# A change to a kernel

A Trainium2 kernel in Tile. Each change is traced through the code before it is run; then its result is given, and at the end why.

## The inputs

The reference program's inputs, by name, type and shape:

~~~text
x: float32 [8, 256, 512]
ctx_2048: float32 [8, 256, 512]
g_xattn: float32 [2]
g_ffn: float32 [2]
L0_xattn_w: float32 [512]
L0_xattn_u: float32 [512]
L0_ffn_W1: float32 [2048, 512]
L0_ffn_W2: float32 [512, 2048]
L0_ffn_W3: float32 [2048, 512]
L1_xattn_time_decay: float32 [512]
L1_xattn_time_first: float32 [512]
L1_ffn_gate_w: float32 [8, 512]
L1_ffn_w1: float32 [8, 1024, 512]
L1_ffn_w2: float32 [8, 512, 1024]
L1_ffn_w3: float32 [8, 1024, 512]
~~~

## The kernel

This version passes the check below.

~~~python
from contextlib import ExitStack
import concourse.bass as bass
import concourse.tile as tile
from concourse import mybir
from concourse._compat import with_exitstack
from concourse.masks import make_identity
FP = mybir.dt.float32
U32 = mybir.dt.uint32
I32 = mybir.dt.int32
AF = mybir.ActivationFunctionType
ALU = mybir.AluOpType
AX = mybir.AxisListType
PSUM = bass.MemoryType.PSUM
DRAM = bass.MemoryType.DRAM
P = 128
T = 256
NS = 8
NT = NS * T
NB = T // P
D = 512
DC = D // P
TG = 512
NG = 4
H0 = 2048
HH = 1024
KC = HH // P
NE = 8
EPS = 1e-5
NEG = -1e38
JITTER2 = 0.02
MOST = 69.0
PARTS = ((0, 256), (256, 336))
CAP = 592
BLOCKS = -(-CAP // P)
EARLY = (6, 7)
ROW = D + 4
NOBODY = 60000.0
@with_exitstack
def flamingo_kernel(
    ctx: ExitStack,
    tc: tile.TileContext,
    xT: bass.AP,
    ctxT: bass.AP,
    g_xattn: bass.AP,
    g_ffn: bass.AP,
    w0: bass.AP,
    u0: bass.AP,
    W1T: bass.AP,
    W2T: bass.AP,
    W3T: bass.AP,
    td1: bass.AP,
    tf1: bass.AP,
    gateT: bass.AP,
    w1T: bass.AP,
    w2T: bass.AP,
    w3T: bass.AP,
    had: bass.AP,
    out: bass.AP,
):
    nc = tc.nc
    const = ctx.enter_context(tc.tile_pool(name="const", bufs=1))
    wts = ctx.enter_context(tc.tile_pool(name="wts", bufs=2))
    work = ctx.enter_context(tc.tile_pool(name="work", bufs=2))
    small = ctx.enter_context(tc.tile_pool(name="small", bufs=2))
    dram = ctx.enter_context(tc.tile_pool(name="dram", bufs=1, space=DRAM))
    ps_gl = ctx.enter_context(tc.tile_pool(name="ps_gl", bufs=3, space=PSUM))
    ps_o = ctx.enter_context(tc.tile_pool(name="ps_o", bufs=3, space=PSUM))
    ps_st = ctx.enter_context(tc.tile_pool(name="ps_st", bufs=2, space=PSUM))
    def v4(name):
        return work.tile([P, DC, T], FP, tag="v4", name=name, bufs=11)
    def u2(shape, name):
        return work.tile(shape, FP, tag="u2", name=name, bufs=16)
    def h1(width, name):
        return work.tile([P, width], FP, tag="h1", name=name, bufs=17)
    def flat(ap):
        return ap.rearrange("p a t -> p (a t)")
    queue = dram.tile([NE * NT, ROW], FP, name="queue")
    x_in = xT.rearrange("(c p) t -> p c t", p=P)
    ctx_in = ctxT.rearrange("(c p) t -> p c t", p=P)
    x = {}
    def load_x(s):
        x[s] = v4(f"x{s}")
        nc.sync.dma_start(out=x[s], in_=x_in[:, :, s * T : (s + 1) * T])
    def load_ctx(l, s):
        t = v4(f"c{l}_{s}")
        nc.sync.dma_start(out=t, in_=ctx_in[:, :, s * T : (s + 1) * T])
        return t
    def load_w13(src1, src3, name):
        a = wts.tile([P, DC, HH], FP, tag="w1", name=f"w1_{name}")
        b = wts.tile([P, DC, HH], FP, tag="w3", name=f"w3_{name}")
        nc.sync.dma_start(out=a, in_=src1.rearrange("(c p) h -> p c h", p=P))
        nc.sync.dma_start(out=b, in_=src3.rearrange("(c p) h -> p c h", p=P))
        return a, b
    def load_w2(src, name):
        a = wts.tile([P, KC, D], FP, tag="w2", name=f"w2_{name}")
        nc.sync.dma_start(out=a, in_=src.rearrange("(k p) d -> p k d", p=P))
        return a
    def load_const(src, shape, name):
        t = const.tile(shape, FP, tag=name, name=name)
        nc.scalar.dma_start(out=t, in_=src)
        return t
    load_x(0)
    first_ctx = load_ctx(0, 0)
    w2h = [wts.tile([P, KC, D], FP, tag="w2", name=f"w2_{n}") for n in "ab"]
    turned = dram.tile([H0, D], FP, name="turned")
    def by_kj(ap, i):
        return ap.rearrange("(k j i) d -> i k j d", j=8, i=16)[i]
    for i in range(16):
        nc.sync.dma_start(out=w2h[i // KC][:, i % KC, :], in_=by_kj(W2T, i))
    wcol = [load_const(w0, [P, DC], "w0c"), load_const(td1, [P, DC], "w1c")]
    ucol = [load_const(u0, [P, DC], "u0c"), load_const(tf1, [P, DC], "u1c")]
    tgx = load_const(g_xattn.partition_broadcast(P), [P, 2], "tgx")
    tgf = load_const(g_ffn.partition_broadcast(P), [P, 2], "tgf")
    hadm = load_const(had, [P, P], "hadm")
    gate = load_const(gateT, [P, DC, NE], "gate")
    w13 = [load_w13(W1T[:, :HH], W3T[:, :HH], "a")]
    def constant(shape, name, dt=FP):
        return const.tile(shape, dt, tag=name, name=name)
    mean_m = constant([P, P], "mean_m")
    nc.vector.memset(mean_m, 1.0 / D)
    ones = constant([P, P], "ones")
    nc.vector.memset(ones, 1.0)
    mhalf = constant([P, 1], "mhalf")
    nc.vector.memset(mhalf, -0.5)
    ident = constant([P, P], "ident")
    make_identity(nc, ident)
    before = constant([P, P], "before")
    nc.gpsimd.affine_select(
        out=before, in_=ones, compare_op=ALU.is_gt, fill=0.0, base=0,
        pattern=[[1, P]], channel_multiplier=-1,
    )
    rank = constant([P, NE], "rank")
    home = constant([P, NE], "home")
    for e in range(NE):
        nc.vector.memset(rank[:, e : e + 1], float(NE - e))
        nc.vector.memset(home[:, e : e + 1], float(e * NT))
    token_i = constant([P, NT // P], "token_i", I32)
    nc.gpsimd.iota(token_i, pattern=[[P, NT // P]], base=0, channel_multiplier=1)
    token = constant([P, NT // P], "token")
    nc.vector.tensor_copy(token, token_i)
    taken = constant([P, NB, NE], "taken")
    nc.vector.memset(taken, 0.0)
    empty = constant([P, 1, ROW], "empty")
    nc.gpsimd.memset(empty[:, :, :D], 0.0)
    nc.gpsimd.memset(empty[:, :, D:], NOBODY)
    def clear_queues():
        for e in range(NE):
            nc.sync.dma_start(
                out=queue[e * NT : e * NT + BLOCKS * P, :].rearrange("(b p) d -> p b d", p=P),
                in_=empty.to_broadcast([P, BLOCKS, ROW]),
            )
            yield
    had16 = constant([P, P], "had16")
    nc.vector.tensor_tensor(had16, hadm, hadm[:, 112:113].to_broadcast([P, P]), ALU.mult)
    for base, sign in ((0, 1), (15, -1)):
        nc.gpsimd.affine_select(
            out=had16, in_=had16, compare_op=ALU.is_ge, fill=0.0, base=base,
            pattern=[[-16 * sign, 8], [0, 16]], channel_multiplier=sign,
        )
    gate_ps = ps_st.tile([P, NE], FP, tag="st", name="gate_mean")
    for c in range(DC):
        nc.tensor.matmul(gate_ps, lhsT=mean_m, rhs=gate[:, c, :], start=(c == 0), stop=(c == DC - 1))
    for c in range(DC):
        nc.vector.tensor_tensor(gate[:, c, :], gate[:, c, :], gate_ps, ALU.subtract)
    nc.scalar.activation(tgx, tgx, AF.Tanh)
    nc.scalar.activation(tgf, tgf, AF.Tanh)
    tgf_half = constant([P, 1], "tgf_half")
    nc.vector.tensor_scalar(tgf_half, tgf[:, 1:2], 0.5, None, ALU.mult)
    nc.scalar.activation(wcol[1], wcol[1], AF.Exp)
    nc.vector.tensor_scalar(wcol[1], wcol[1], -1.0, None, ALU.mult)
    decay = constant([P, DC], "decay")
    nc.scalar.activation(decay, wcol[1], AF.Exp)
    less = constant([P, DC], "less")
    nc.vector.tensor_scalar(less, ucol[1], -1.0, 0.0, ALU.mult, ALU.min)
    more_u = constant([P, DC], "more_u")
    nc.vector.tensor_scalar(more_u, ucol[1], 0.0, None, ALU.min)
    nw0 = constant([P, DC], "nw0")
    nc.vector.tensor_scalar(nw0, wcol[0], -1.0, None, ALU.mult)
    def layernorm(src, dst, name):
        s2 = u2([P, 2, T], f"s2_{name}")
        s1 = h1(T, f"s1_{name}")
        nc.vector.tensor_tensor(s2, src[:, 0:2, :], src[:, 2:4, :], ALU.add)
        nc.vector.tensor_tensor(s1, s2[:, 0, :], s2[:, 1, :], ALU.add)
        yield
        mean = ps_st.tile([P, 1, T], FP, tag="st", name=f"mean_{name}")
        nc.tensor.matmul(mean[:, 0, :], lhsT=mean_m, rhs=s1, start=True, stop=True)
        nc.vector.tensor_tensor(dst, src, mean.to_broadcast([P, DC, T]), ALU.subtract)
        yield
        sq = v4(f"sq_{name}")
        nc.scalar.activation(sq, dst, AF.Square)
        q2 = u2([P, 2, T], f"q2_{name}")
        q1 = h1(T, f"q1_{name}")
        nc.vector.tensor_tensor(q2, sq[:, 0:2, :], sq[:, 2:4, :], ALU.add)
        nc.vector.tensor_tensor(q1, q2[:, 0, :], q2[:, 1, :], ALU.add)
        yield
        var = ps_st.tile([P, NB], FP, tag="st", name=f"var_{name}")
        for b in range(NB):
            nc.tensor.matmul(
                var[:, b : b + 1], lhsT=q1[:, b * P : (b + 1) * P], rhs=mean_m[:, 0:1], start=True, stop=True
            )
        rs = small.tile([P, NB], FP, tag="rs", name=f"rs_{name}", bufs=4)
        nc.vector.tensor_scalar(rs, var, EPS, None, ALU.add)
        nc.gpsimd.tensor_tensor(rs, rs, mhalf.to_broadcast([P, NB]), ALU.pow)
        yield
        rstd = ps_st.tile([P, 1, T], FP, tag="st", name=f"rstd_{name}")
        for b in range(NB):
            nc.tensor.transpose(rstd[:, 0, b * P : (b + 1) * P], rs[:, b : b + 1].to_broadcast([P, P]), ident)
        nc.vector.tensor_tensor(dst, dst, rstd.to_broadcast([P, DC, T]), ALU.mult)
        yield
    def wkv(l, s, cx=None):
        if cx is None:
            cx = load_ctx(l, s)
        k = v4(f"k{l}_{s}")
        yield from layernorm(x[s], k, f"k{l}_{s}")
        for hf in range(2):
            cs = slice(2 * hf, 2 * hf + 2)
            one = (decayed_max, bounded)[l]
            yield from one(f"{l}_{s}_{hf}", 2 * hf, k[:, cs, :], cx[:, cs, :], x[s][:, cs, :])
    def attend(l, num, den, xx):
        nc.vector.reciprocal(den, den)
        yield
        nc.vector.tensor_tensor(num, num, den, ALU.mult)
        nc.vector.scalar_tensor_tensor(xx, num, tgx[:, l : l + 1], xx, ALU.mult, ALU.add)
        yield
    def decayed_max(name, c0, kk, vv, xx):
        o, a2, e2, ev, p, q = (u2([P, 2, T + 1], f"{n}_{name}") for n in ("o", "a2", "e2", "ev", "p", "q"))
        dd = u2([P, 2, T], f"dd_{name}")
        nc.vector.memset(o[:, :, 0:1], NEG)
        for t in (a2, e2, ev):
            nc.vector.memset(t[:, :, 0:1], 0.0)
        for j in range(2):
            nc.vector.tensor_tensor_scan(
                o[:, j, 1:], wcol[0][:, c0 + j : c0 + j + 1].to_broadcast([P, T]), kk[:, j, :], NEG, ALU.add, ALU.max
            )
        nc.vector.tensor_tensor(dd, kk, o[:, :, :T], ALU.subtract)
        yield
        for j in range(2):
            c = c0 + j
            nc.scalar.activation(a2[:, j, 1:], dd[:, j, :], AF.Relu, bias=nw0[:, c : c + 1])
            nc.scalar.activation(e2[:, j, 1:], dd[:, j, :], AF.Relu, scale=-1.0, bias=wcol[0][:, c : c + 1])
        nc.scalar.activation(a2[:, :, 1:], a2[:, :, 1:], AF.Exp, scale=-1.0)
        nc.scalar.activation(e2[:, :, 1:], e2[:, :, 1:], AF.Exp, scale=-1.0)
        for j in range(2):
            c = c0 + j
            nc.vector.tensor_scalar(dd[:, j, :], dd[:, j, :], ucol[0][:, c : c + 1], MOST, ALU.add, ALU.min)
        nc.scalar.activation(dd, dd, AF.Exp)
        yield
        nc.vector.tensor_tensor(ev[:, :, 1:], e2[:, :, 1:], vv, ALU.mult)
        nc.vector.tensor_tensor_scan(flat(q), flat(a2), flat(e2), 0.0, ALU.mult, ALU.add)
        nc.vector.tensor_tensor_scan(flat(p), flat(a2), flat(ev), 0.0, ALU.mult, ALU.add)
        yield
        num, den = ev[:, :, :T], e2[:, :, :T]
        nc.vector.tensor_tensor(den, dd, q[:, :, :T], ALU.add)
        nc.vector.tensor_tensor(num, dd, vv, ALU.mult)
        nc.vector.tensor_tensor(num, num, p[:, :, :T], ALU.add)
        yield from attend(0, num, den, xx)
    def bounded(name, c0, kk, vv, xx):
        e1, e2, ev = (u2([P, 2, T], f"{n}_{name}") for n in ("e1", "e2", "ev"))
        p, q = (u2([P, 2, T + 1], f"{n}_{name}") for n in "pq")
        nc.vector.memset(q[:, :, 0:1], 1.0)
        nc.vector.tensor_copy(p[:, :, 0:1], vv[:, :, 0:1])
        for j in range(2):
            c = c0 + j
            nc.scalar.activation(e1[:, j, :], kk[:, j, :], AF.Exp, bias=less[:, c : c + 1])
            nc.scalar.activation(e2[:, j, :], kk[:, j, :], AF.Exp, bias=more_u[:, c : c + 1])
        yield
        nc.vector.tensor_tensor(ev, e1, vv, ALU.mult)
        for new, src in ((q, e1), (p, ev)):
            for j in range(2):
                c = c0 + j
                nc.vector.tensor_tensor_scan(
                    new[:, j, 1:], decay[:, c : c + 1].to_broadcast([P, T]), src[:, j, :], 0.0, ALU.mult, ALU.add
                )
        yield
        nc.vector.tensor_tensor(ev, e2, vv, ALU.mult)
        nc.vector.tensor_tensor(e2, e2, q[:, :, :T], ALU.add)
        nc.vector.tensor_tensor(ev, ev, p[:, :, :T], ALU.add)
        yield from attend(1, ev, e2, xx)
    def transform(mat, i, scale):
        w = w2h[i // KC][:, i % KC, :]
        ps = ps_o.tile([P, D], FP, tag="o", name=f"fw_{i}")
        nc.tensor.matmul(ps, lhsT=mat, rhs=w, start=True, stop=True)
        nc.scalar.activation(w, ps, AF.Copy, scale=scale)
    def fwht_kj():
        for i in range(16):
            transform(hadm, i, 1.0)
            if i % 4 == 3:
                lo = i - 3
                for m in range(lo, i + 1):
                    nc.sync.dma_start(out=by_kj(turned, m), in_=w2h[m // KC][:, m % KC, :])
            yield
    def fwht_i():
        for h in range(2):
            nc.sync.dma_start(
                out=w2h[h], in_=turned[h * HH : (h + 1) * HH, :].rearrange("(k p) d -> p k d", p=P)
            )
        yield
        for k in range(16):
            transform(had16, k, 0.5 / H0 ** 0.5)
            yield
    def dispatch(s):
        stats = small.tile([P, NB, 6], FP, tag="stats", name=f"stats_{s}")
        stat = small.tile([P, NB, 2], FP, tag="stat", name=f"stat_{s}")
        rs = small.tile([P, NB, 1], FP, tag="rs_t", name=f"rs_t_{s}")
        shift = small.tile([P, NB, 1], FP, tag="shift", name=f"shift_{s}")
        xts = []
        for b in range(NB):
            tp = ps_st.tile([P, D], FP, tag="st", name=f"xt_{s}_{b}")
            for c in range(DC):
                nc.tensor.transpose(tp[:, c * P : (c + 1) * P], x[s][:, c, b * P : (b + 1) * P], ident)
            xt = u2([P, D], f"xr_{s}_{b}")
            nc.scalar.copy(xt, tp)
            r0 = (s * NB + b) * P
            nc.sync.dma_start(out=out[r0 : r0 + P, :], in_=xt)
            nc.vector.bn_stats(stats[:, b, :], xt)
            nc.vector.bn_aggr(stat[:, b, :], stats[:, b, :])
            xts.append(xt)
            yield
        nc.vector.tensor_scalar(rs, stat[:, :, 1:2], EPS, None, ALU.add)
        nc.gpsimd.tensor_tensor(rs[:, :, 0], rs[:, :, 0], mhalf.to_broadcast([P, NB]), ALU.pow)
        lg_ps = ps_st.tile([P, NB, NE], FP, tag="st", name=f"lg_{s}")
        for b in range(NB):
            for c in range(DC):
                nc.tensor.matmul(
                    lg_ps[:, b, :],
                    lhsT=x[s][:, c, b * P : (b + 1) * P],
                    rhs=gate[:, c, :],
                    start=(c == 0),
                    stop=(c == DC - 1),
                )
        yield
        nc.vector.scalar_tensor_tensor(shift, stat[:, :, 0:1], -1.0, rs, ALU.mult, ALU.mult)
        def full(name):
            return small.tile([P, NB, NE], FP, tag=name, name=f"{name}_{s}")
        def col(name):
            return small.tile([P, NB, 1], FP, tag=name, name=f"{name}_{s}")
        def wide(t):
            return t.to_broadcast([P, NB, NE])
        def each(t):
            return t.rearrange("p (o e) -> p o e", o=1).to_broadcast([P, NB, NE])
        lg, ab, fac, df, pos, sel = (full(n) for n in ("lg", "ab", "fac", "df", "pos", "sel"))
        oh = [full("oh0"), full("oh1")]
        mx, sm = col("mx"), col("sm")
        meta = small.tile([P, NB, 4], FP, tag="meta", name=f"meta_{s}")
        nc.vector.tensor_copy(meta[:, :, 0], token[:, s * NB : (s + 1) * NB])
        nc.vector.tensor_tensor(lg, lg_ps, wide(rs), ALU.mult)
        nc.vector.scalar_tensor_tensor(ab, lg, -1.0, lg, ALU.mult, ALU.max)
        for r in range(2):
            nc.vector.tensor_reduce(mx, lg, AX.X, ALU.max)
            nc.vector.tensor_tensor(pos, lg, wide(mx), ALU.is_equal)
            nc.vector.tensor_tensor(pos, pos, each(rank), ALU.mult)
            nc.vector.tensor_reduce(sm, pos, AX.X, ALU.max)
            if r == 0:
                nc.vector.tensor_copy(meta[:, :, 1:2], sm)
            nc.vector.tensor_tensor(oh[r], each(rank), wide(sm), ALU.is_equal)
            nc.vector.tensor_tensor(fac, ab, wide(mx), ALU.max)
            nc.vector.tensor_tensor(df, wide(mx), lg, ALU.subtract)
            nc.vector.scalar_tensor_tensor(fac, fac, JITTER2, df, ALU.mult, ALU.is_ge)
            nc.scalar.activation(df, df, AF.Exp, scale=-1.0)
            nc.vector.tensor_tensor(df, df, fac, ALU.mult)
            nc.vector.tensor_reduce(sm, df, AX.X, ALU.add)
            nc.vector.reciprocal(sm, sm)
            nc.vector.tensor_scalar(meta[:, :, 2 + r : 3 + r], sm, tgf_half, None, ALU.mult)
            if r == 0:
                nc.vector.scalar_tensor_tensor(lg, oh[0], -1e30, lg, ALU.mult, ALU.add)
            yield
        nc.vector.tensor_tensor(sel, oh[0], oh[1], ALU.add)
        nc.vector.tensor_tensor(taken[:, 1, :], taken[:, 0, :], sel[:, 0, :], ALU.add)
        n_ps = ps_st.tile([P, NB, NE], FP, tag="st", name=f"n_{s}")
        nc.tensor.matmul(n_ps, lhsT=before, rhs=sel, start=True, stop=False)
        nc.tensor.matmul(n_ps, lhsT=ones, rhs=taken, start=False, stop=True)
        nc.vector.tensor_tensor(taken[:, 0, :], taken[:, 1, :], sel[:, 1, :], ALU.add)
        nc.vector.tensor_tensor(pos, n_ps, each(home), ALU.add)
        if s == NS - 1:
            nc.vector.tensor_tensor(pos, pos, each(gap), ALU.add)
        places = []
        for r in range(2):
            nc.vector.tensor_tensor(oh[r], oh[r], pos, ALU.mult)
            nc.vector.tensor_reduce(sm, oh[r], AX.X, ALU.add)
            pl = small.tile([P, NB], U32, tag=f"pl{r}", name=f"pl{r}_{s}")
            nc.vector.tensor_copy(pl, sm[:, :, 0])
            places.append(pl)
        yield
        for b in range(NB):
            row = u2([P, ROW], f"row_{s}_{b}")
            nc.scalar.activation(row[:, :D], xts[b], AF.Identity, scale=rs[:, b, :], bias=shift[:, b, :])
            nc.gpsimd.tensor_copy(row[:, D:ROW], meta[:, b, :])
            for r in range(2):
                nc.gpsimd.indirect_dma_start(
                    out=queue[:, :],
                    out_offset=bass.IndirectOffsetOnAxis(ap=places[r][:, b : b + 1], axis=0),
                    in_=row,
                    in_offset=None,
                )
            yield
    def hidden(xn, w1, w3, k, width, name):
        cols = slice(k * P, (k + 1) * P)
        if 2 * width <= 512:
            both = ps_gl.tile([P, 2, width], FP, tag="gl", name=f"gl_{name}")
            gp, lp = both[:, 0, :], both[:, 1, :]
        else:
            gp = ps_gl.tile([P, width], FP, tag="gl", name=f"gp_{name}")
            lp = ps_gl.tile([P, width], FP, tag="gl", name=f"lp_{name}")
        for ps, w in ((gp, w1), (lp, w3)):
            for c in range(DC):
                nc.tensor.matmul(ps, lhsT=w[:, c, cols], rhs=xn(c)[:, :width], start=(c == 0), stop=(c == DC - 1))
        t = h1(width, f"t_{name}")
        nc.scalar.activation(t, gp, AF.Tanh, scale=0.5)
        nc.vector.scalar_tensor_tensor(t, t, 1.0, gp, ALU.add, ALU.mult)
        nc.vector.tensor_tensor(t, t, lp, ALU.mult)
        return t
    def run(bg, n):
        for _ in range(n):
            if next(bg, bg) is bg:
                return
    def chain(*gens):
        for gen in gens:
            yield from gen
    def take(gen):
        for _ in gen:
            pass
    xns = {}
    def ffn_norm(s):
        xns[s] = v4(f"xn_{s}")
        yield from layernorm(x[s], xns[s], f"f_{s}")
    def ffn_hidden(s, bg, n):
        hs = []
        for k in range(2 * KC):
            hs.append(hidden(lambda c: xns[s][:, c, :], *w13[k // KC], k % KC, T, f"f{s}_{k}"))
            run(bg, n)
        return hs
    def ffn_out(s, hs, bg, n):
        for c in range(DC):
            o = ps_o.tile([P, T], FP, tag="o", name=f"o_f{s}_{c}")
            for k in range(2 * KC):
                nc.tensor.matmul(
                    o, lhsT=w2h[k // KC][:, k % KC, c * P : (c + 1) * P], rhs=hs[k],
                    start=(k == 0), stop=(k == 2 * KC - 1),
                )
                if k % 4 == 3:
                    run(bg, n)
            nc.vector.scalar_tensor_tensor(
                x[s][:, c, :], o, tgf[:, 0:1], x[s][:, c, :], ALU.mult, ALU.add
            )
    experts = {}
    def load_expert(e):
        a, b = load_w13(w1T[e], w3T[e], f"e{e}")
        experts[e] = (a, b, load_w2(w2T[e], f"e{e}"))
    def unpack(e, mt, n, name):
        who = small.tile([P, n], U32, tag="who", name=f"who_{name}", bufs=5)
        nc.gpsimd.tensor_copy(who, mt[:, :, 0])
        wt, wb = (small.tile([P, n], FP, tag=t, name=f"{t}_{name}", bufs=5) for t in ("wt", "wb"))
        first = float(NE - e)
        nc.vector.scalar_tensor_tensor(wt, mt[:, :, 1], first, mt[:, :, 2], ALU.is_equal, ALU.mult)
        nc.vector.scalar_tensor_tensor(wb, mt[:, :, 1], first, mt[:, :, 3], ALU.not_equal, ALU.mult)
        nc.vector.tensor_tensor(wt, wt, wb, ALU.add)
        return who, wt
    def turn(r, dsts, name, rows=P):
        tp = ps_st.tile([P, DC, P], FP, tag="st", name=f"rt_{name}")
        for c in range(DC):
            nc.tensor.transpose(tp[:, c, :rows], r[:rows, c * P : (c + 1) * P], ident[:rows, :rows])
        for dst, cs in dsts:
            nc.scalar.copy(dst, tp[:, cs, :rows])
    parts, metas = {}, {}
    def prepare(e, i):
        lo, width = PARTS[i]
        name = f"{e}_{i}"
        n = -(-width // P)
        mt = small.tile([P, n, 4], FP, tag="mt", name=f"mt_{name}", bufs=5)
        r0 = e * NT + lo
        nc.sync.dma_start(out=mt, in_=queue[r0 : r0 + n * P, D:ROW].rearrange("(b p) d -> p b d", p=P))
        metas[name] = unpack(e, mt, n, f"e{name}")
        per = DC if DC * width <= DC * T else 2
        tiles = [v4(f"q_{name}_{j}") for j in range(DC // per)]
        views = [
            t.rearrange("p c t -> p (c t)")[:, : per * width].rearrange("p (c t) -> p c t", c=per)
            for t in tiles
        ]
        yield
        for b in range(n):
            rows = min(P, width - b * P)
            bs = slice(b * P, b * P + rows)
            r = u2([P, D], f"r_{name}_{b}")
            nc.sync.dma_start(out=r[:rows, :], in_=queue[r0 + b * P : r0 + b * P + rows, :D])
            dsts = [(v[:, :, bs], slice(j * per, (j + 1) * per)) for j, v in enumerate(views)]
            turn(r, dsts, f"{name}_{b}", rows)
            yield
        parts[name] = lambda c: views[c // per][:, c % per, :]
    def old_rows(who, b, end, name):
        g = u2([P, D], f"g_{name}")
        nc.gpsimd.indirect_dma_start(
            out=g, out_offset=None, in_=out[:end, :],
            in_offset=bass.IndirectOffsetOnAxis(ap=who[:, b : b + 1], axis=0),
            bounds_check=end - 1, oob_is_err=False,
        )
        return g
    def new_rows(who, b, g, end):
        nc.gpsimd.indirect_dma_start(
            out=out[:end, :],
            out_offset=bass.IndirectOffsetOnAxis(ap=who[:, b : b + 1], axis=0),
            in_=g, in_offset=None, bounds_check=end - 1, oob_is_err=False,
        )
    def compute(e, xq, wt, g, width, name, bg=iter(()), n=0):
        w1, w3, w2 = experts[e]
        blocks = [(b, min(P, width - b * P)) for b in range(len(g))]
        ys = [ps_o.tile([P, D], FP, tag="o", name=f"y_{name}_{b}") for b, _ in blocks]
        pending = []
        def add(k, t):
            for b, rows in blocks:
                nc.tensor.matmul(
                    ys[b][:rows, :], lhsT=t[:, b * P : b * P + rows], rhs=w2[:, k, :],
                    start=(k == 0), stop=(k == KC - 1),
                )
        for k in range(KC):
            pending.append((k, hidden(xq, w1, w3, k, width, f"{name}_{k}")))
            if k > 0:
                add(*pending.pop(0))
            run(bg, n)
        add(*pending.pop(0))
        for b, rows in blocks:
            nc.vector.scalar_tensor_tensor(
                g[b][:rows, :], ys[b][:rows, :], wt[:rows, b : b + 1], g[b][:rows, :], ALU.mult, ALU.add
            )
    def expert_part(e, xq, meta, width, name, bg, n, end=NT, needed=None):
        who, wt = meta
        blocks = range(-(-width // P))
        g = [old_rows(who, b, end, f"{name}_{b}") for b in blocks]
        if needed is None:
            compute(e, xq, wt, g, width, name, bg, n)
        else:
            with tc.If(needed > 0):
                compute(e, xq, wt, g, width, name)
        for b in blocks:
            new_rows(who, b, g[b], end)
    bg = chain(wkv(0, 0, first_ctx), ffn_norm(0))
    fw = fwht_kj()
    run(bg, 2)
    for _ in fw:
        run(bg, 1)
    fw = fwht_i()
    run(fw, 1)
    load_x(1)
    w13.append(load_w13(W1T[:, HH:], W3T[:, HH:], "b"))
    for _ in bg:
        run(fw, 1)
    take(fw)
    for s in range(NS):
        gens = []
        if s + 1 < NS:
            gens += [wkv(0, s + 1), ffn_norm(s + 1)]
        if s > 0:
            gens += [wkv(1, s - 1), dispatch(s - 1)]
        else:
            gens += [clear_queues()]
        bg = chain(*gens)
        if s + 2 < NS:
            load_x(s + 2)
        hs = ffn_hidden(s, bg, 2)
        if s == NS - 1:
            take(bg)
            n_ps = ps_st.tile([P, NE], FP, tag="st", name="n_early")
            nc.tensor.matmul(n_ps, lhsT=ones, rhs=taken[:, 0, :], start=True, stop=True)
            gap = constant([P, NE], "gap")
            nc.vector.memset(gap, 0.0)
            for e in EARLY:
                nc.vector.tensor_scalar(
                    gap[:, e : e + 1], n_ps[:, e : e + 1], -1.0, float(PARTS[0][1]), ALU.mult, ALU.add
                )
            nc.vector.tensor_scalar(gap, gap, 0.0, None, ALU.max)
            bg = chain(*(prepare(e, 0) for e in EARLY))
            load_expert(EARLY[0])
        ffn_out(s, hs, bg, 2)
        take(bg)
    def part(e, i, bg, n, end=NT, needed=None):
        name = f"{e}_{i}"
        expert_part(e, parts[name], metas[name], PARTS[i][1], name, bg, n, end, needed)
    bg = chain(wkv(1, NS - 1), dispatch(NS - 1))
    for e in EARLY:
        if e not in experts:
            load_expert(e)
        part(e, 0, bg, 2, NT - T)
    take(bg)
    n_ps = ps_st.tile([P, NE], FP, tag="st", name="n_all")
    nc.tensor.matmul(n_ps, lhsT=ones, rhs=taken[:, 0, :], start=True, stop=True)
    length = constant([P, NE], "length")
    nc.vector.tensor_tensor(length, n_ps, gap, ALU.add)
    over = constant([1, NE], "over")
    nc.vector.tensor_scalar(over, length[0:1, :], float(PARTS[1][0]), None, ALU.is_gt)
    needs = constant([1, NE], "needs", I32)
    nc.vector.tensor_copy(needs, over)
    more = constant([1, NE + 1], "more")
    more_i = constant([1, NE + 1], "more_i", I32)
    def count_overflow():
        nc.vector.memset(more, 0.0)
        for lo in range(CAP, NT, P):
            nc.vector.tensor_scalar(over, length[0:1, :], float(lo), None, ALU.is_gt)
            nc.vector.tensor_tensor(more[:, :NE], more[:, :NE], over, ALU.add)
        nc.vector.tensor_reduce(more[:, NE:], more[:, :NE], AX.X, ALU.add)
        nc.vector.tensor_copy(more_i, more)
    order = [*EARLY, *(e for e in range(NE) if e not in EARLY)]
    todo = [(e, i) for e in order for i in range(len(PARTS)) if i or e not in EARLY]
    busy = [mybir.EngineType.PE, mybir.EngineType.Activation, mybir.EngineType.DVE]
    ready = 0
    def prepare_on(at):
        nonlocal ready
        want = at + 1
        while want < len(todo) and todo[want][1]:
            want += 1
        while ready <= min(want, len(todo) - 1):
            ready += 1
            yield from prepare(*todo[ready - 1])
    take(prepare_on(-1))
    for at, (e, i) in enumerate(todo):
        nxt = order.index(e) + 1
        if nxt < NE and order[nxt] not in experts:
            load_expert(order[nxt])
        needed = None
        if i:
            needed = nc.values_load(needs[0:1, e : e + 1], engines=busy, min_val=0, max_val=1)
        bg = prepare_on(at)
        part(e, i, bg, 1, NT, needed)
        take(bg)
    count_overflow()
    at = constant([P, 1], "at")
    def longer(e, n):
        experts[e] = (*load_w13(w1T[e], w3T[e], f"l{e}"), load_w2(w2T[e], f"l{e}"))
        nc.vector.tensor_scalar(at, token[:, 0:1], float(CAP), None, ALU.add)
        with tc.For_i(0, n, 1):
            used, row_f = (small.tile([P, 1], FP, tag=t, name=f"{t}_{e}") for t in ("used", "row_f"))
            row_i = small.tile([P, 1], U32, tag="row_i", name=f"row_i_{e}")
            nc.vector.tensor_scalar(row_f, length[:, e : e + 1], -1.0, None, ALU.add)
            nc.vector.tensor_tensor(used, at, row_f, ALU.is_le)
            nc.vector.tensor_tensor(row_f, at, row_f, ALU.min)
            nc.vector.tensor_scalar(row_f, row_f, float(e * NT), None, ALU.add)
            nc.vector.tensor_copy(row_i, row_f)
            nc.vector.tensor_scalar(at, at, float(P), None, ALU.add)
            r = u2([P, ROW], f"r_l{e}")
            nc.gpsimd.indirect_dma_start(
                out=r, out_offset=None, in_=queue[:, :],
                in_offset=bass.IndirectOffsetOnAxis(ap=row_i[:, 0:1], axis=0),
            )
            mt = small.tile([P, 1, 4], FP, tag="mt", name=f"mt_l{e}", bufs=5)
            nc.vector.tensor_copy(mt[:, 0, :], r[:, D:ROW])
            nc.vector.tensor_scalar(mt[:, 0, 0:1], mt[:, 0, 0:1], -NOBODY, None, ALU.add)
            nc.vector.tensor_tensor(mt[:, 0, 0:1], mt[:, 0, 0:1], used, ALU.mult)
            nc.vector.tensor_scalar(mt[:, 0, 0:1], mt[:, 0, 0:1], NOBODY, None, ALU.add)
            meta = unpack(e, mt, 1, f"l{e}")
            t = v4(f"q_l{e}")
            turn(r, [(t[:, :, :P], slice(0, DC))], f"l{e}")
            expert_part(e, lambda c: t[:, c, :P], meta, P, f"l{e}", iter(()), 0)
    total = nc.values_load(more_i[0:1, NE : NE + 1], min_val=0, max_val=NE * -(-(NT - CAP) // P))
    with tc.If(total > 0):
        for e in range(NE):
            n = nc.values_load(more_i[0:1, e : e + 1], min_val=0, max_val=-(-(NT - CAP) // P))
            with tc.If(n > 0):
                longer(e, n)
def kernel(**inputs):
    import numpy as np
    import concourse.bacc as bacc
    from concourse.bass_utils import run_bass_kernel_spmd
    a = {n: np.asarray(v) for n, v in inputs.items()}
    def cols(v):
        return v.reshape(DC, P).T
    had = np.array([[1.0]], np.float32)
    while had.shape[0] < P:
        had = np.block([[had, had], [had, -had]])
    laid = {
        "xT": a["x"].reshape(-1, D).T,
        "ctxT": a["ctx_2048"].reshape(-1, D).T,
        "g_xattn": a["g_xattn"],
        "g_ffn": a["g_ffn"],
        "w0": cols(a["L0_xattn_w"]),
        "u0": cols(a["L0_xattn_u"]),
        "W1T": a["L0_ffn_W1"].T,
        "W2T": a["L0_ffn_W2"].T,
        "W3T": a["L0_ffn_W3"].T,
        "td1": cols(a["L1_xattn_time_decay"]),
        "tf1": cols(a["L1_xattn_time_first"]),
        "gateT": a["L1_ffn_gate_w"].T.reshape(DC, P, NE).transpose(1, 0, 2),
        "w1T": a["L1_ffn_w1"].transpose(0, 2, 1),
        "w2T": a["L1_ffn_w2"].transpose(0, 2, 1),
        "w3T": a["L1_ffn_w3"].transpose(0, 2, 1),
        "had": had,
    }
    nc = bacc.Bacc("TRN2", target_bir_lowering=False, num_devices=1)
    arrays, args = {}, []
    for name, v in laid.items():
        v = np.ascontiguousarray(v)
        arrays[f"in_{name}"] = v
        args.append(nc.dram_tensor(f"in_{name}", v.shape, mybir.dt.from_np(v.dtype), kind="ExternalInput").ap())
    args.append(nc.dram_tensor("out_0", (NG * TG, D), FP, kind="ExternalOutput").ap())
    with tile.TileContext(nc) as tc:
        flamingo_kernel(tc, *args)
    r = run_bass_kernel_spmd(nc, [arrays], core_ids=[0])
    return r.results[0]["out_0"].reshape(a["x"].shape)
~~~

## The check

Each version is built for the chip and then run in the instruction-level simulator with its race detector on. The run must end, and the outputs must be finite and agree with the reference within bounds. A version can fail by a data race, a semaphore race, a deadlock, NaN or inf, wrong values, a read of memory that it has not written, or a refusal by the build. The simulator fills memory that was never written with NaN and refuses most reads of bytes that still belong to an earlier tile. Tile gives a tile its slot at its first write; tiles of one tag take their slots in the order in which the code first writes them, while other ready work may be reordered; a deadlock over slots is found when the kernel is built. The race detector takes semaphore waits and drains, with what follows from them, as order. Queue order serves between TensorE's matmuls and transposes, except in the row-tile case below; on another engine it does not order a compute instruction's write after an earlier compute instruction's read, whatever the distance. It also counts as data races, when nothing orders them, two engines on one PSUM bank and 32-partition quadrant, reads included; two matmuls from different row tiles of one tiling mode into one bank and quadrant; and two Pool instructions in which different Q7 cores both read or both write the same 16 partitions, the cores being counted from each operand's start partition. A wait on an engine's compute instruction covers its earlier compute instructions. Most reads of SBUF or PSUM bytes last written under another tensor's name are refused, padding included.

## Change 1, to the kernel above

~~~diff
--- before.py
+++ after.py
@@ -85,16 +85,12 @@
         t = v4(f"c{l}_{s}")
         nc.sync.dma_start(out=t, in_=ctx_in[:, :, s * T : (s + 1) * T])
         return t
-    def load_w13(src1, src3, name):
-        a = wts.tile([P, DC, HH], FP, tag="w1", name=f"w1_{name}")
-        b = wts.tile([P, DC, HH], FP, tag="w3", name=f"w3_{name}")
-        nc.sync.dma_start(out=a, in_=src1.rearrange("(c p) h -> p c h", p=P))
-        nc.sync.dma_start(out=b, in_=src3.rearrange("(c p) h -> p c h", p=P))
-        return a, b
-    def load_w2(src, name):
-        a = wts.tile([P, KC, D], FP, tag="w2", name=f"w2_{name}")
-        nc.sync.dma_start(out=a, in_=src.rearrange("(k p) d -> p k d", p=P))
-        return a
+    def new_w13(name):
+        return tuple(wts.tile([P, DC, HH], FP, tag=t, name=f"{t}_{name}") for t in ("w1", "w3"))
+    def fill_w13(tiles, *srcs):
+        for t, src in zip(tiles, srcs):
+            nc.sync.dma_start(out=t, in_=src.rearrange("(c p) h -> p c h", p=P))
+        return tiles
     def load_const(src, shape, name):
         t = const.tile(shape, FP, tag=name, name=name)
         nc.scalar.dma_start(out=t, in_=src)
@@ -113,7 +109,7 @@
     tgf = load_const(g_ffn.partition_broadcast(P), [P, 2], "tgf")
     hadm = load_const(had, [P, P], "hadm")
     gate = load_const(gateT, [P, DC, NE], "gate")
-    w13 = [load_w13(W1T[:, :HH], W3T[:, :HH], "a")]
+    w13 = [fill_w13(new_w13("a"), W1T[:, :HH], W3T[:, :HH])]
     def constant(shape, name, dt=FP):
         return const.tile(shape, dt, tag=name, name=name)
     mean_m = constant([P, P], "mean_m")
@@ -443,9 +439,14 @@
                 x[s][:, c, :], o, tgf[:, 0:1], x[s][:, c, :], ALU.mult, ALU.add
             )
     experts = {}
+    def new_expert(name):
+        return (*new_w13(name), wts.tile([P, KC, D], FP, tag="w2", name=f"w2_{name}"))
+    def fill_expert(tiles, e):
+        fill_w13(tiles, w1T[e], w3T[e])
+        nc.sync.dma_start(out=tiles[2], in_=w2T[e].rearrange("(k p) d -> p k d", p=P))
+        return tiles
     def load_expert(e):
-        a, b = load_w13(w1T[e], w3T[e], f"e{e}")
-        experts[e] = (a, b, load_w2(w2T[e], f"e{e}"))
+        experts[e] = fill_expert(new_expert(f"e{e}"), e)
     def unpack(e, mt, n, name):
         who = small.tile([P, n], U32, tag="who", name=f"who_{name}", bufs=5)
         nc.gpsimd.tensor_copy(who, mt[:, :, 0])
@@ -500,38 +501,49 @@
             out_offset=bass.IndirectOffsetOnAxis(ap=who[:, b : b + 1], axis=0),
             in_=g, in_offset=None, bounds_check=end - 1, oob_is_err=False,
         )
-    def compute(e, xq, wt, g, width, name, bg=iter(()), n=0):
-        w1, w3, w2 = experts[e]
+    def compute(weights, xq, wt, g, width, name, bg=iter(()), n=0, leave=None):
+        w1, w3, w2 = weights
         blocks = [(b, min(P, width - b * P)) for b in range(len(g))]
         ys = [ps_o.tile([P, D], FP, tag="o", name=f"y_{name}_{b}") for b, _ in blocks]
-        pending = []
-        def add(k, t):
+        ts = []
+        def add(k, b, rows):
+            nc.tensor.matmul(
+                ys[b][:rows, :], lhsT=ts[k][:, b * P : b * P + rows], rhs=w2[:, k, :],
+                start=(k == 0), stop=(k == KC - 1),
+            )
+        for k in range(KC):
+            ts.append(hidden(xq, w1, w3, k, width, f"{name}_{k}"))
+            if k > 0 and leave is None:
+                for block in blocks:
+                    add(k - 1, *block)
+            run(bg, n)
+        for b, rows in blocks:
+            for k in range(KC - 1 if leave is None else 0, KC):
+                add(k, b, rows)
+            if leave is not None:
+                weigh(g[b], ys[b], wt, b, rows)
+                leave(b)
+        if leave is None:
             for b, rows in blocks:
-                nc.tensor.matmul(
-                    ys[b][:rows, :], lhsT=t[:, b * P : b * P + rows], rhs=w2[:, k, :],
-                    start=(k == 0), stop=(k == KC - 1),
-                )
-        for k in range(KC):
-            pending.append((k, hidden(xq, w1, w3, k, width, f"{name}_{k}")))
-            if k > 0:
-                add(*pending.pop(0))
-            run(bg, n)
-        add(*pending.pop(0))
-        for b, rows in blocks:
-            nc.vector.scalar_tensor_tensor(
-                g[b][:rows, :], ys[b][:rows, :], wt[:rows, b : b + 1], g[b][:rows, :], ALU.mult, ALU.add
-            )
-    def expert_part(e, xq, meta, width, name, bg, n, end=NT, needed=None):
+                weigh(g[b], ys[b], wt, b, rows)
+    def weigh(g, y, wt, b, rows):
+        nc.vector.scalar_tensor_tensor(
+            g[:rows, :], y[:rows, :], wt[:rows, b : b + 1], g[:rows, :], ALU.mult, ALU.add
+        )
+    def expert_part(weights, xq, meta, width, name, bg, n, end=NT, needed=None, last=False):
         who, wt = meta
         blocks = range(-(-width // P))
         g = [old_rows(who, b, end, f"{name}_{b}") for b in blocks]
         if needed is None:
-            compute(e, xq, wt, g, width, name, bg, n)
+            compute(weights, xq, wt, g, width, name, bg, n)
         else:
             with tc.If(needed > 0):
-                compute(e, xq, wt, g, width, name)
-        for b in blocks:
-            new_rows(who, b, g[b], end)
+                compute(
+                    weights, xq, wt, g, width, name, leave=(lambda b: new_rows(who, b, g[b], end)) if last else None
+                )
+        if not last:
+            for b in blocks:
+                new_rows(who, b, g[b], end)
     bg = chain(wkv(0, 0, first_ctx), ffn_norm(0))
     fw = fwht_kj()
     run(bg, 2)
@@ -540,7 +552,7 @@
     fw = fwht_i()
     run(fw, 1)
     load_x(1)
-    w13.append(load_w13(W1T[:, HH:], W3T[:, HH:], "b"))
+    w13.append(fill_w13(new_w13("b"), W1T[:, HH:], W3T[:, HH:]))
     for _ in bg:
         run(fw, 1)
     take(fw)
@@ -571,9 +583,9 @@
             load_expert(EARLY[0])
         ffn_out(s, hs, bg, 2)
         take(bg)
-    def part(e, i, bg, n, end=NT, needed=None):
+    def part(e, i, bg, n, end=NT, needed=None, last=False):
         name = f"{e}_{i}"
-        expert_part(e, parts[name], metas[name], PARTS[i][1], name, bg, n, end, needed)
+        expert_part(experts[e], parts[name], metas[name], PARTS[i][1], name, bg, n, end, needed, last)
     bg = chain(wkv(1, NS - 1), dispatch(NS - 1))
     for e in EARLY:
         if e not in experts:
@@ -597,6 +609,41 @@
             nc.vector.tensor_tensor(more[:, :NE], more[:, :NE], over, ALU.add)
         nc.vector.tensor_reduce(more[:, NE:], more[:, :NE], AX.X, ALU.add)
         nc.vector.tensor_copy(more_i, more)
+    place = constant([P, 1], "place")
+    def longer(e, n, spare):
+        fill_expert(spare, e)
+        nc.vector.tensor_scalar(place, token[:, 0:1], float(CAP), None, ALU.add)
+        with tc.For_i(0, n, 1):
+            used, row_f = (small.tile([P, 1], FP, tag=t, name=f"{t}_{e}") for t in ("used", "row_f"))
+            row_i = small.tile([P, 1], U32, tag="row_i", name=f"row_i_{e}")
+            nc.vector.tensor_scalar(row_f, length[:, e : e + 1], -1.0, None, ALU.add)
+            nc.vector.tensor_tensor(used, place, row_f, ALU.is_le)
+            nc.vector.tensor_tensor(row_f, place, row_f, ALU.min)
+            nc.vector.tensor_scalar(row_f, row_f, float(e * NT), None, ALU.add)
+            nc.vector.tensor_copy(row_i, row_f)
+            nc.vector.tensor_scalar(place, place, float(P), None, ALU.add)
+            r = u2([P, ROW], f"r_l{e}")
+            nc.gpsimd.indirect_dma_start(
+                out=r, out_offset=None, in_=queue[:, :],
+                in_offset=bass.IndirectOffsetOnAxis(ap=row_i[:, 0:1], axis=0),
+            )
+            mt = small.tile([P, 1, 4], FP, tag="mt", name=f"mt_l{e}", bufs=5)
+            nc.vector.tensor_copy(mt[:, 0, :], r[:, D:ROW])
+            nc.vector.tensor_scalar(mt[:, 0, 0:1], mt[:, 0, 0:1], -NOBODY, None, ALU.add)
+            nc.vector.tensor_tensor(mt[:, 0, 0:1], mt[:, 0, 0:1], used, ALU.mult)
+            nc.vector.tensor_scalar(mt[:, 0, 0:1], mt[:, 0, 0:1], NOBODY, None, ALU.add)
+            meta = unpack(e, mt, 1, f"l{e}")
+            t = v4(f"q_l{e}")
+            turn(r, [(t[:, :, :P], slice(0, DC))], f"l{e}")
+            expert_part(spare, lambda c: t[:, c, :P], meta, P, f"l{e}", iter(()), 0)
+    def overflow():
+        spare = new_expert("spare")
+        total = nc.values_load(more_i[0:1, NE : NE + 1], min_val=0, max_val=NE * -(-(NT - CAP) // P))
+        with tc.If(total > 0):
+            for e in range(NE):
+                n = nc.values_load(more_i[0:1, e : e + 1], min_val=0, max_val=-(-(NT - CAP) // P))
+                with tc.If(n > 0):
+                    longer(e, n, spare)
     order = [*EARLY, *(e for e in range(NE) if e not in EARLY)]
     todo = [(e, i) for e in order for i in range(len(PARTS)) if i or e not in EARLY]
     busy = [mybir.EngineType.PE, mybir.EngineType.Activation, mybir.EngineType.DVE]
@@ -612,48 +659,18 @@
     take(prepare_on(-1))
     for at, (e, i) in enumerate(todo):
         nxt = order.index(e) + 1
+        if nxt == len(EARLY) + 1 and i == 0:
+            count_overflow()
+            overflow()
         if nxt < NE and order[nxt] not in experts:
             load_expert(order[nxt])
         needed = None
         if i:
-            needed = nc.values_load(needs[0:1, e : e + 1], engines=busy, min_val=0, max_val=1)
+            engines = busy + [mybir.EngineType.Pool] * (at == len(todo) - 1)
+            needed = nc.values_load(needs[0:1, e : e + 1], engines=engines, min_val=0, max_val=1)
         bg = prepare_on(at)
-        part(e, i, bg, 1, NT, needed)
+        part(e, i, bg, 1, NT, needed, at == len(todo) - 1)
         take(bg)
-    count_overflow()
-    at = constant([P, 1], "at")
-    def longer(e, n):
-        experts[e] = (*load_w13(w1T[e], w3T[e], f"l{e}"), load_w2(w2T[e], f"l{e}"))
-        nc.vector.tensor_scalar(at, token[:, 0:1], float(CAP), None, ALU.add)
-        with tc.For_i(0, n, 1):
-            used, row_f = (small.tile([P, 1], FP, tag=t, name=f"{t}_{e}") for t in ("used", "row_f"))
-            row_i = small.tile([P, 1], U32, tag="row_i", name=f"row_i_{e}")
-            nc.vector.tensor_scalar(row_f, length[:, e : e + 1], -1.0, None, ALU.add)
-            nc.vector.tensor_tensor(used, at, row_f, ALU.is_le)
-            nc.vector.tensor_tensor(row_f, at, row_f, ALU.min)
-            nc.vector.tensor_scalar(row_f, row_f, float(e * NT), None, ALU.add)
-            nc.vector.tensor_copy(row_i, row_f)
-            nc.vector.tensor_scalar(at, at, float(P), None, ALU.add)
-            r = u2([P, ROW], f"r_l{e}")
-            nc.gpsimd.indirect_dma_start(
-                out=r, out_offset=None, in_=queue[:, :],
-                in_offset=bass.IndirectOffsetOnAxis(ap=row_i[:, 0:1], axis=0),
-            )
-            mt = small.tile([P, 1, 4], FP, tag="mt", name=f"mt_l{e}", bufs=5)
-            nc.vector.tensor_copy(mt[:, 0, :], r[:, D:ROW])
-            nc.vector.tensor_scalar(mt[:, 0, 0:1], mt[:, 0, 0:1], -NOBODY, None, ALU.add)
-            nc.vector.tensor_tensor(mt[:, 0, 0:1], mt[:, 0, 0:1], used, ALU.mult)
-            nc.vector.tensor_scalar(mt[:, 0, 0:1], mt[:, 0, 0:1], NOBODY, None, ALU.add)
-            meta = unpack(e, mt, 1, f"l{e}")
-            t = v4(f"q_l{e}")
-            turn(r, [(t[:, :, :P], slice(0, DC))], f"l{e}")
-            expert_part(e, lambda c: t[:, c, :P], meta, P, f"l{e}", iter(()), 0)
-    total = nc.values_load(more_i[0:1, NE : NE + 1], min_val=0, max_val=NE * -(-(NT - CAP) // P))
-    with tc.If(total > 0):
-        for e in range(NE):
-            n = nc.values_load(more_i[0:1, e : e + 1], min_val=0, max_val=-(-(NT - CAP) // P))
-            with tc.If(n > 0):
-                longer(e, n)
 def kernel(**inputs):
     import numpy as np
     import concourse.bacc as bacc
~~~

### Trace

1. Hunks in order.
   - `load_w13`/`load_w2` split into `new_w13`/`fill_w13`. Tags w1 and w3, 2 slots each.
   - `w13` call sites "a" and "b" rewritten.
   - `new_expert`/`fill_expert` added, with tag w2 also at 2 slots.
   - `compute` takes `weights` and `leave`, keeps `ts` (tag h1), and calls the new `weigh`.
   - `expert_part` takes `weights` and `last`. When last, the scatters to `out` move into the If.
   - `part` passes `experts[e]` and `last`.
   - `longer` and `overflow` move up. The constant `at` becomes `place`, and one `spare` weight set serves all eight experts.
   - The `todo` loop calls `count_overflow(); overflow()` mid-way, and the last `values_load` adds Pool.

2. Are the split loaders the same transfers? `new_w13("a")` gives names w1_a and w3_a with shape [P, DC, HH]. `fill_w13(tiles, *srcs)` zips w1 with src1 and w3 with src3 under the same rearrange. `fill_expert` adds `tiles[2]` from `w2T[e]` as "(k p) d -> p k d". First writes still go w1, w3, w2, all on sync. Each returned tuple unpacks as before.

3. Accumulation in `compute` with `leave is None`, KC=8.
   - k=0 computes only `hidden`.
   - k=1 appends ts[1], then `add(0, *block)` for every block with start=True. k=4 adds 3. k=7 adds 6.
   - Afterwards `range(KC - 1, KC)` gives k=7 with stop=True. Every k is added once, in order.
   - The blocks' groups lie in separate ps_o tiles, hence separate banks, so no start flag clears another group's bits (the Trainium skill's PSUM page makes the clear cover one bank by its quadrants).
   - Keeping Python references in `ts` does not extend a slot, since release follows the last access.

4. Accumulation with `leave` set. Only `at == len(todo) - 1` reaches it. order = [6,7,0,1,2,3,4,5], and todo begins (6,1),(7,1),(0,0),(0,1) and ends (5,1), so the last has i=1 and `needed` is not None.
   - Width is 336, giving blocks (0,128), (1,128), (2,80).
   - The k loop issues 8 hiddens with no adds, so 8 h1 slots are live out of 17.
   - Each hidden takes gp and lp from ps_gl (3 slots), released by its own ACT and DVE readers. No reader there depends on a ys matmul, so no cycle forms.
   - Block 0 then runs k=0..7, `weigh`, `leave(0)`, and likewise blocks 1 and 2. The three ys tiles fill ps_o's 3 slots exactly, and earlier parts' ys are released by their weigh operations.

5. Could PE writing ys[1] collide with DVE reading ys[0]? They are different tiles of at least a bank each, so different banks. `weigh` reads one PSUM tensor (y) and SBUF g, with a pointer scalar `wt`. All start at partition 0, so operands are legal and share a quadrant.

6. Scatter inside the If. `new_rows` is issued from gpsimd, so Pool must branch on `needed`. The line `engines = busy + [mybir.EngineType.Pool] * (at == len(todo) - 1)` gives `[Pool] * True` there and `[]` elsewhere. `busy` is not mutated. Other parts keep Pool outside, where their scatter still stands under `if not last`. The branch's DVE write of g[b] followed by the Pool DMA read is an ordinary tracked dependence.

7. What if needed is 0 for the last part? No scatter occurs. Before, unmodified gathered rows went back to where they came from. Skipping that leaves `out` equal, because expert 5 then has no entry from position 256 on.

8. With needed=1, can an early scatter of block 0 spoil block 1? All three `old_rows` gathers precede the If, and one expert's queue names a token once, so rows are disjoint. Padding holds NOBODY=60000, above `bounds_check=end - 1`, and is dropped. Within block 2, partitions 80..127 of g are unmodified old rows and go back unchanged.

9. Where does `overflow` run? The condition is nxt == 3 and i == 0.
   - at=0: e=6, nxt=1, no.
   - at=1: e=7, nxt=2, no; this trip loads expert 0 as order[2].
   - at=2: e=0, nxt=3, i=0, yes.
   - at=3: i=1, no. Later trips have a larger nxt. It runs exactly once.

10. Weight slots at that point. First writes in w1 are e6, e7, e0 (slot of 6, last read in part(6,1) at at=0), spare (slot of 7, last read in part(7,1) at at=1), then e1 by the `load_expert(order[nxt])` just after. Does spare need anything later than itself? Expert 7 is finished in code. Expert 0 keeps the other slot and is not needed released. e1 takes spare's slot after the last `longer` access. No circular wait. Had spare been placed one trip earlier, it would have met a live expert; `i == 0` together with nxt == 3 avoids that.

11. Spare is first written inside nested Ifs and rewritten for each e. In `longer`, `fill_expert(spare, e)` precedes every read, so expert 1 cannot read expert 0's weights even if e=0's If is skipped. Its WAR against the previous loop's matmuls is tracked on one tile. `place` has the same form as the old `at`, first written in a conditional. `experts[e]` is no longer overwritten by `longer`, so expert 0's live tiles survive.

12. Other tags during overflow. `take(prepare_on(-1))` walks want 0→2 and prepares (6,1), (7,1), (0,0). At at=0 and at=1, want stays 2 and nothing is added. At at=2, `prepare_on(at)` comes after overflow. Live are one v4 of 11 and one who/wt pair of 5. `longer` needs one v4, one mt, one who, one wt, and two u2 of 16. It fits.

13. Are values ready? `length`, `over`, `needs`, `more` and `more_i` are created before the loop, and `take(bg)` ended dispatch(7) earlier, so queue rows and `out` rows are written in code order first. `count_overflow` reuses `over` after `needs` copied it, on DVE with tracked order. `weigh` and `overflow` are closures defined before their first call.

14. Does moving overflow ahead of the remaining parts lose an update? Suppose expert 0 has length 620. Overflow adds to positions 592..619. Later part(0,1) gathers those rows in block 2's partitions 80..107, after overflow's scatter through tracked `out` accesses, and writes them back unchanged. The additions survive. Sums over experts commute up to rounding.

15. The branch now stands mid-kernel, with expert 0's loads possibly in flight. Semaphore balance across skipped branches and the loop's reset are generated by the builder. The printed code shows no manual semaphore, and the If with nested loops had the same shape before. A small uncertainty stays.

16. Weighing: no fault was found on any schedule. The riskiest new access is spare's write into a slot shared with expert 7, closed by `nxt == len(EARLY) + 1 and i == 0`, after part(7,1). Next is the Pool scatter inside the last If, closed by the Pool entry in `engines`. The forecast is a pass, with residual doubt on a tile first written in one conditional and reused in its siblings.

Verdict before the run: it passes the check (chance of passing: 84 in 100).

### Result

The version deadlocked.

~~~text
DeadlockException: Deadlock detected!
Tile who_l0_5840 (needed by I-5790, BassTileConditionalBlock from kernel.py::642) is waiting for a slot of tag 'who' of pool 'small' (bufs=5); only 1 of that tag's slots is held (by who_e0_0_5364), but this control-flow block can't start until as many are free as its body uses.
If the tiles on a line above must be live at the same time, raise bufs= for their tag or give some of them another tag.
  line 709, in kernel: with tile.TileContext(nc) as tc:
~~~

## Trying a fix

The message says that the block holding who_l0 needs more free slots of tag 'who' (bufs=5) than the four left beside who_e0_0. `overflow` unrolls `longer` for eight experts, so its body makes eight who tiles; likely all five slots are wanted, since the old kernel passed with the same eight at its end, when none was held. Change 1's mid-loop `overflow()` runs after `prepare_on(-1)` unpacked part (0,0) but before that part reads who and wt. They stay held until after the block, which cannot start. Step 12 counted one live pair per iteration instead. A repair must free the block from slots held across it. wt, also bufs=5, has the same slip. Separate tags in `unpack` mend both and keep the move; bufs=6 would likely raise the demand too.

~~~diff
--- before.py
+++ after.py
@@ -448,8 +448,8 @@
     def load_expert(e):
         experts[e] = fill_expert(new_expert(f"e{e}"), e)
-    def unpack(e, mt, n, name):
-        who = small.tile([P, n], U32, tag="who", name=f"who_{name}", bufs=5)
+    def unpack(e, mt, n, name, own="", bufs=5):
+        who = small.tile([P, n], U32, tag=f"who{own}", name=f"who_{name}", bufs=bufs)
         nc.gpsimd.tensor_copy(who, mt[:, :, 0])
-        wt, wb = (small.tile([P, n], FP, tag=t, name=f"{t}_{name}", bufs=5) for t in ("wt", "wb"))
+        wt, wb = (small.tile([P, n], FP, tag=t + own, name=f"{t}_{name}", bufs=bufs) for t in ("wt", "wb"))
         first = float(NE - e)
         nc.vector.scalar_tensor_tensor(wt, mt[:, :, 1], first, mt[:, :, 2], ALU.is_equal, ALU.mult)
@@ -633,5 +633,5 @@
             nc.vector.tensor_tensor(mt[:, 0, 0:1], mt[:, 0, 0:1], used, ALU.mult)
             nc.vector.tensor_scalar(mt[:, 0, 0:1], mt[:, 0, 0:1], NOBODY, None, ALU.add)
-            meta = unpack(e, mt, 1, f"l{e}")
+            meta = unpack(e, mt, 1, f"l{e}", "_l", 2)
             t = v4(f"q_l{e}")
             turn(r, [(t[:, :, :P], slice(0, DC))], f"l{e}")
~~~

Only the overflow block uses the three new tags, so part (0,0) cannot hold their slots. Six small tiles add 192 bytes a partition after padding, likely within the space left. The mt tiles are free after unpacking. Of v4 one slot is held, and ten remain for eight tiles; spare needs one of two weight slots, the other being expert 0's. The main doubt is spare, first written in a nested branch and reused by its siblings. Chance of passing: 77 in 100.

The patched version passed the check.

The run confirms that with separate tags the block no longer waits on part (0, 0); the patched version was not run on a chip. The patch cures the fault and keeps the move. In the block, who, wt and wb now turn over in two slots. The cause's "must free" is too strong: by the rule below, nine slots for eight tiles and the held one would do. That wt would block and wb needed its tag was not tested alone.

## Why change 1 failed

A control-flow block can't start until each tag has as many free slots as there are tiles first written in its body; the rule comes from the message. A tag with fewer slots than the body's tiles works only while none is held by a tile that the body does not use, such as `who_e0_0` here: the ask is capped at `bufs`. The cap follows from the runs: the first kernel passed with eight `who` tiles in five slots, and the patched one with eight in two. Before the change the block stood after the whole `todo` loop, when no prepared part was live.

On a chip. The build stops while the instructions are being ordered, so no program exists and nothing reaches a chip.

The trace in hindsight. Step 12 went wrong at "`longer` needs one v4, one mt, one who, one wt, and two u2 of 16. It fits." It counted one expert, as if the block asked at its start only for what one expert holds at a time. The unrolled `range(NE)` under one outer If gives eight `v4` tiles, which fit with the one held in 11, and sixteen `u2` tiles, which fit in 16 with none held. Step 12 had itself listed the live who/wt pair.

Step 15 passed the move because the If "had the same shape before". The shape was the same, but the tiles live at its start were not. Step 10 tested only the weight tags for a circular wait. Its aside that spare placed one trip earlier would have met a live expert is also false: at the same place in the `at == 1` trip expert 0 is not yet loaded, and spare would take the slot of expert 6, whose last part has ended. In step 7 the "unmodified gathered rows" did not exist: with no entry from position 256 on, every index is `NOBODY` and the bounds check drops it. Its conclusion holds.

The printed `prepare_on(-1)`, the later `part(0, 0)` and `bufs=5` showed the held slot; that a block needs its slots at its start is what the message supplies. Steps 9 and 14 recount correctly.

To carry over. When a control-flow block in Tile stands where earlier tiles are still live, count for each tag every tile first written in its unrolled body, nested blocks included, plus the tiles held across it, against `bufs`. A tag whose body tiles alone exceed `bufs` can work only while none of its slots is held across the block by a tile that the body does not use.
